# A change to a kernel

A Trainium2 kernel in raw Bass. Each change is traced through the code before it is run; then its result is given, and at the end why.

## The inputs

From the reference program:

~~~python
kernel_name = 'mk_gnn_resnorm_d4_gnn_r32_eda0b3'
~~~

The reference program's inputs, by name, type and shape:

~~~text
x: float32 [3125, 64]
src: int32 [100000]
dst: int32 [100000]
edge_attr_16: float32 [100000, 16]
edge_attr_64: float32 [100000, 64]
edge_attr_9: float32 [100000, 9]
edge_type_64: int32 [100000]
edge_weight1: float32 [100000, 1]
L0_gnn_W_l: float32 [64, 64]
L0_gnn_b_l: float32 [64]
L0_gnn_W_r: float32 [64, 64]
L0_gnn_b_r: float32 [64]
L0_gnn_W_e: float32 [16, 64]
L0_gnn_att: float32 [4, 16]
L0_gnn_bias: float32 [64]
L0_gnn_gamma: float32 [64]
L0_gnn_beta: float32 [64]
L1_gnn_Wq: float32 [64, 128]
L1_gnn_Cqk: float32 [64, 9, 128]
L1_gnn_Cv: float32 [64, 9, 128]
L1_gnn_k_w1: float32 [64, 64]
L1_gnn_k_b1: float32 [64]
L1_gnn_k_w2: float32 [64, 128]
L1_gnn_k_b2: float32 [128]
L1_gnn_v_w1: float32 [64, 64]
L1_gnn_v_b1: float32 [64]
L1_gnn_v_w2: float32 [64, 128]
L1_gnn_v_b2: float32 [128]
L1_gnn_W_out: float32 [128, 64]
L1_gnn_W_self: float32 [64, 64]
L1_gnn_gamma: float32 [64]
L1_gnn_beta: float32 [64]
L2_gnn_Wq: float32 [64, 64]
L2_gnn_bq: float32 [64]
L2_gnn_Wk: float32 [64, 64]
L2_gnn_bk: float32 [64]
L2_gnn_Wv: float32 [64, 64]
L2_gnn_bv: float32 [64]
L2_gnn_Wo: float32 [64, 64]
L2_gnn_bo: float32 [64]
L2_gnn_Wf: float32 [64, 64]
L2_gnn_bf: float32 [64]
L2_gnn_gamma: float32 [64]
L2_gnn_beta: float32 [64]
L3_gnn_basis: float32 [64, 64, 64]
L3_gnn_comp: float32 [64, 64]
L3_gnn_bias: float32 [64]
L3_gnn_res_w: float32 [64, 64]
L3_gnn_res_b: float32 [64]
L3_gnn_gamma: float32 [64]
L3_gnn_beta: float32 [64]
~~~

## The kernel

This version passes the check below. Parts that the changes do not touch are left out, as marked.

~~~python
import concourse.bass as bass
from concourse import mybir
from contextlib import ExitStack
F32 = mybir.dt.float32
I32 = mybir.dt.int32
BF16 = mybir.dt.bfloat16
F32R = mybir.dt.float32r
U16 = mybir.dt.uint16
ALU = mybir.AluOpType
ACT = mybir.ActivationFunctionType
AX = mybir.AxisListType
NODES, EDGES, D = 3125, 100000, 64
P = 128
K = 25
NP = NODES // K
NPAD = P * K
C = 8
J = 784
NCH = J // C
EPAD = P * J
RELS = 64
SH = 9
CH = 16
HEADS = [4, 8, 4, 4]
SUMS = [68, 136, 68, 64]
# ... lines 26 to 31 stand in the diff
    return 0 if t < PICK_FROM else (2, 1, 2, 1, 2)[(t - PICK_FROM) % 5]
PICKED = [(t, c) for t in range(NCH) for c in range(C - picks(t), C)]
PICK_AT = [sum(picks(q) for q in range(t)) for t in range(NCH)]
ROWS_AT = [sum(C - picks(q) for q in range(t % 4, t + 1, 4)) for t in range(NCH)]
assert len(PICKED) == 8 * BATCHES
BATCHES3 = 13
MASKS = RELS // 4
MASKED_CHUNKS = 88
LAST_MASK = [MASKED_CHUNKS * (i + 1) // BATCHES3 - 1 for i in range(BATCHES3)]
def masks_before(t):
    i = sum(last < t for last in LAST_MASK)
    if i == BATCHES3:
        return MASKS * BATCHES3
    begin = LAST_MASK[i - 1] + 1 if i else 0
    return MASKS * i + MASKS * (t - begin) // (LAST_MASK[i] + 1 - begin)
MASKS_AT = [masks_before(t) for t in range(NCH + 1)]
def columns_made():
    made, left = [0] * NCH, 0
    for t in range(NCH):
# ... lines 51 to 71 left out
def graph_kernel(nc, x, dst_shifted, src, ea16t, ea64t, ea9t, etype, ew, src8, type8, w64, we8, cfix, w1, w2, b1, b2, wout, vecs, basis,
# ... lines 73 to 83 left out
    relidx = dram("relidx", [P, J], I32)
# ... lines 85 to 89 left out
    def unique(name):
        uses[name] = uses.get(name, 0) + 1
        return name if uses[name] == 1 else f"{name}_{uses[name]}"
    top = ExitStack()
    with top:
        def sb(name, shape, dt=F32, ctx=top):
            return ctx.enter_context(nc.sbuf_tensor(unique(name), shape, dt))
# ... lines 97 to 108 left out
        END_AT = sb("END_AT", [P, K], I32)
        START_AT = sb("START_AT", [P, K], I32)
        FIRST_DST = sb("FIRST_DST", [P, 1], I32)
        CARRY_AT = sb("CARRY_AT", [P, 1], I32)
        PASS = sb("PASS", [P, 1])
        SC = [sb(f"SC{b}", [P, max(ROW), 1 + C]) for b in range(2)]
        SRC = sb("SRC", [P, J], I32)
        parked = top.enter_context(nc.semaphore("parked"))
# ... lines 117 to 121 left out
        def phase_semaphore(name):
            sem = nc.alloc_semaphore(unique(name))
# ... lines 124 to 131 left out
        class Steps:
            def __init__(self, eng, sem, base=0):
                self.eng, self.sem, self.base, self.n = eng, sem, base, 0
            def do(self, ins):
                ins.then_inc(self.sem, 1)
                self.n += 1
                return ins
            def wait(self, back=0):
                self.eng.wait_ge(self.sem, self.base + (self.n - back))
            def then(self, ins):
                self.do(ins)
# ... lines 143 to 154 left out
        def wait(eng, sem, value):
            if not isinstance(value, int) or value > 0:
                eng.wait_ge(sem, value)
                if eng is nc.sync and not isinstance(value, int):
                    eng.sem_inc(parked, 1)
# ... lines 160 to 166 left out
        spread_zeroed = top.enter_context(nc.semaphore("spread_zeroed"))
        carry_nulled = [top.enter_context(nc.semaphore(f"carry_nulled{l}")) for l in range(4)]
# ... lines 169 to 175 left out
        with ExitStack() as ctx:
            def s(name):
                return phase_semaphore(name)
            DSTX = sb("DSTX", [P, 2, J], I32, ctx)
            NEXT = sb("NEXT", [P, 2], I32, ctx)
            TYPES = sb("TYPES", [P, J], I32, ctx)
            RIDX = sb("RIDX", [P, J], I32, ctx)
            TH = sb("TH", [P, KT], I32, ctx)
# ... lines 184 to 186 left out
            AT_SEG = sb("AT_SEG", [P, KT], I32, ctx)
            GS = sb("GS", [P, KT, SEG], I32, ctx)
            ST = sb("ST", [P, 6, KT], F32, ctx)
            FB = ctx.enter_context(nc.psum_tensor(unique("FB"), [P, 512], F32))
            PR = [ctx.enter_context(nc.psum_tensor(unique(f"PR{b}"), [P, 512], F32)) for b in range(2)]
# ... lines 192 to 318 left out
        def project(weights, n_out, biases, tables, keep, spread_at=None, spread_tab=spread, width=64, relations=None, pieces=None):
            per = 512 // n_out
            units = [(k, min(per, K - k)) for k in range(0, K, per)]
            with ExitStack() as ctx:
# ... lines 323 to 330 left out
                PT = [ctx.enter_context(nc.psum_tensor(unique(f"PT{b}"), [P, 512], F32)) for b in range(2)]
                PO = [ctx.enter_context(nc.psum_tensor(unique(f"PO{b}"), [P, 512], F32)) for b in range(4)]
                if relations is not None:
                    whi_all, wlo_all = relations
                    BASIS = sb("BASIS", [64, P, 64], F32, ctx)
                    PW = [ctx.enter_context(nc.psum_tensor(unique(f"PW{b}"), [P, 512], F32)) for b in range(2)]
                    basis_in, rel_w, rel_hi, rel_lo = s("basis_in"), s("rel_w"), s("rel_hi"), s("rel_lo")
                if pieces is not None:
                    KV3, NODE_F = pieces
                    REST = sb("REST", [P, K, 128], F32, ctx)
                    NODE = sb("NODE", [P, K], I32, ctx)
# ... lines 342 to 346 left out
                with nc.Block() as block:
# ... lines 348 to 376 left out
                    def _(act):
                        for g, (k0, m) in enumerate(GROUPS):
                            act.wait_ge(t_done, g + 1)
                            nc.scalar.activation(XT[:, k0 * P:(k0 + m) * P], PT[g % 2][0:64, 0:m * P], ACT.Copy)\
                              .then_inc(t_copied, 1)
                        if pieces is not None:
                            act.wait_ge(m_copied, len(units))
                            nc.scalar.activation(KV3[:, :, 0, :], TAB[:, :, 0:128], ACT.Copy).then_inc(kv_high, 1)
                        if relations is not None:
                            for g in range(8):
                                if pieces is not None and g == 1:
                                    act.wait_ge(kv_rest, 1)
                                    nc.scalar.activation(KV3[:, :, 1, :], REST[:, :, :], ACT.Copy).then_inc(kv_middle, 1)
                                act.wait_ge(rel_w, g + 1)
                                nc.scalar.activation(whi_all[:, :, 8 * g:8 * g + 8],
                                                     PW[g % 2][:, :].rearrange("i (o r) -> i r o", o=8), ACT.Copy)\
                                  .then_inc(rel_hi, 1)
                    @block.vector
                    def _(v):
                        if doubles:
                            nc.vector.tensor_copy(XD[:, :, :], X[:, :, :].rearrange("p k f -> p (k f)").unsqueeze(2)
                                                  .to_broadcast([P, K * D, 2])).then_inc(doubled, 1)
                        for u, (k0, m) in enumerate(units):
                            v.wait_ge(m_done, u + 1)
                            nc.vector.tensor_tensor(
                                TAB[:, k0:k0 + m, :],
                                PO[u % 4][:, 0:m * n_out].rearrange("p (k n) -> p k n", k=m),
                                biases.unsqueeze(1).to_broadcast([P, m, n_out]), ALU.add).then_inc(m_copied, 1)
                        if keep is not None:
                            v.wait_ge(m_copied, len(units))
                            nc.vector.tensor_copy(KEEP[:, :, :], TAB[:, :, keep:keep + 64])\
# ... lines 408 to 414 stand in the diff
                              .then_inc(kv_rest, 1)
                        if relations is not None:
                            for g in range(8):
                                if pieces is not None and g == 2:
                                    v.wait_ge(kv_middle, 1)
                                    nc.vector.tensor_tensor(KV3[:, :, 2, :], REST[:, :, :], KV3[:, :, 1, :],
                                                            ALU.subtract).then_inc(kv_low, 1)
                                v.wait_ge(rel_hi, g + 1)
                                nc.vector.tensor_tensor(wlo_all[:, :, 8 * g:8 * g + 8],
                                                        PW[g % 2][:, :].rearrange("i (o r) -> i r o", o=8),
                                                        whi_all[:, :, 8 * g:8 * g + 8].bitcast(F32),
                                                        ALU.subtract).then_inc(rel_lo, 1)
                    @block.gpsimd
                    def _(pool):
                        if pieces is not None:
                            nc.gpsimd.iota(NODE[:, :], [[1, K]], base=0, channel_multiplier=K).then_inc(numbered, 1)
                        if spread_at is not None:
                            pool.wait_ge(spread_zeroed, 16 * BLANKS)
                            for k in range(K):
# ... lines 434 to 459 left out
        def project_relations(WHI, WLO, XG, xg_in):
            with ExitStack() as ctx:
# ... lines 462 to 467 left out
                PT = [ctx.enter_context(nc.psum_tensor(unique(f"PT{b}"), [P, 512], F32)) for b in range(2)]
                PO = [ctx.enter_context(nc.psum_tensor(unique(f"PO{b}"), [P, 512], F32)) for b in range(6)]
# ... lines 470 to 478 left out
                with nc.Block() as block:
# ... lines 480 to 533 left out
                    def _(act):
                        def high(g):
                            k0, m = GROUPS[g]
                            act.wait_ge(t_done, g + 1)
                            nc.scalar.activation(XT2[:, k0 * P:(k0 + m) * P], PT[g % 2][:, 0:m * P], ACT.Copy)\
                              .then_inc(t_high, 1)
                            nc.scalar.activation(XT[:, k0 * P:(k0 + m) * P], PT[g % 2][0:64, 0:m * P], ACT.Copy)\
# ... lines 541 to 543 left out
                        for u in range(0, K * 8, 2):
# ... lines 545 to 548 left out
                            nc.scalar.activation(YS[k % 3][:, g * 512:(g + 1) * 512], PO[u % 6][:, :], ACT.Copy)\
# ... lines 550 to 593 left out
        def row_view(tab, t):
            return tab.rearrange("(p j) f -> p j f", j=J)[:, bass.ds(t * C, C), :]
        def before(n, b):
            return n - (1 - b)
        class Edges:
            def __init__(self, ctx, layer, tables, indices, deep=2):
                self.layer, self.tables, self.indices, self.deep = layer, tables, indices, deep
                self.H, self.R = HEADS[layer], SUMS[layer]
                self.FE = self.H * CH
                self.weights = self.R > self.FE
                self.running_max = layer < 2
                self.ctx = ctx
                self.N_READY = (10, 8, 7, 7)[layer] + deep - 2
                H, R = self.H, self.R
                self.MS = [SC[b][:, R:R + H, :] for b in range(2)]
                self.IDX = {n: self.pair(f"IDX_{n}", [P, C], I32) for n in indices}
                self.G = [self.several(f"G{g}", [P, C, w]) for g, (_, w, _) in enumerate(tables)]
                if layer == 0:
# ... lines 612 to 617 stand in the diff
                    decays = ctx.enter_context(nc.psum_tensor(unique("DECAYS"), [P, 1024], F32))
                    self.DEC = [decays[:, 0:112 * (1 + C)].rearrange("p (r j) -> p r j", j=1 + C),
                                sb("DEC_REST", [P, R - 112, 1 + C], F32, ctx)]
                else:
                    self.DEC = self.pair("DEC", [P, R, 1 + C])
                self.OUT = self.several("OUT", [P, C, R + H])
                if layer == 0:
                    factors = self.bank("FACTORS")
                    self.EX = [factors[:, 2 * H * C * b:2 * H * C * (b + 1)]
                               .rearrange("p (a h j) -> p a h j", a=2, h=H) for b in range(2)]
                elif layer != 2:
                    self.EX = self.pair("EX", [P, 2, H, C])
                self.ARG = sb("ARG", [P, 2, H, C], F32, ctx)
                self.LG = sb("LG", [P, H, 1 + C], F32, ctx)
                self.BR = sb("BR", [P, H, 1 + C], F32, ctx)
                if layer != 1:
                    self.T1 = sb("T1", [P, C, self.FE], F32, ctx)
                self.idx_in = [self.sem(f"idx_in{b}") for b in range(2)]
                self.attr_in, self.stored = ([self.sem(f"{name}{d}") for d in range(deep)] for name in ("attr_in", "stored"))
                self.rows_in = [[self.sem(f"rows{g}_in{d}") for d in range(deep)] for g in range(len(tables))]
                self.ready, self.a_steps, self.b_steps = self.sem("ready"), self.sem("a_steps"), self.sem("b_steps")
                self.args_ready, self.exps_ready = self.sem("args_ready"), self.sem("exps_ready")
                self.decays_ready, self.scanned = self.sem("decays_ready"), self.sem("scanned")
                self.max_carried = self.sem("max_carried")
                if layer == 2:
                    self.sent = self.sem("sent")
                self.copied_out, self.weighted = self.sem("copied_out"), self.sem("weighted")
                if layer in (0, 2):
                    self.RAW = self.several("RAW", [P, C, 64])
                    if layer == 0:
# ... lines 648 to 657 stand in the diff
                    self.raw_turned, self.held, self.expanded = (self.sem("raw_turned"), self.sem("held"),
                                                                 self.sem("expanded"))
                    self.x_steps, self.first_in = self.sem("x_steps"), self.sem("first_in")
            def sem(self, name):
                return phase_semaphore(name)
            def pair(self, name, shape, dt=F32):
                return [sb(f"{name}{b}", shape, dt, self.ctx) for b in range(2)]
            def several(self, name, shape, dt=F32):
                return [sb(f"{name}{d}", shape, dt, self.ctx) for d in range(self.deep)]
            def place(self, t, n, b):
                return (b, n) if self.deep == 2 else (t % self.deep, t // self.deep)
            def wide(self, name, rows):
                two_banks = self.ctx.enter_context(nc.psum_tensor(unique(name), [P, 1024], F32))
                return two_banks[:, 0:rows * (1 + C)].rearrange("p (r j) -> p r j", j=1 + C)
            def bank(self, name):
                return self.ctx.enter_context(nc.psum_tensor(unique(name), [P, 512], F32))
            def constants(self, eng):
                fills = [(SC[1][:, 0:self.R, :], 0.0), (self.MS[1], NEG), (self.BR[:, :, :], NEG)]
                if self.running_max:
# ... lines 677 to 680 left out
                fills += [(self.OUT[d][:, :, self.R:], 0.0) for d in range(self.deep)]
# ... lines 682 to 693 left out
            def turn(self, act, t, n, b, first):
# ... lines 695 to 700 left out
                    else:
                        wait(act, self.expanded, t - 1)
                if self.layer == 0:
                    if first:
                        wait(act, self.first_in, 16)
                    carry = self.FIRST[:, :].unsqueeze(2) if first else self.XE[1 - b][:, :, C:C + 1]
                    nc.scalar.activation(self.XI[b][:, :, 0:1], carry, ACT.Copy)
                elif first:
                    wait(act, self.first_in, 16)
                    nc.scalar.activation(self.XI[b][:, :, 0:1], self.FIRST[:, :].unsqueeze(2), ACT.Copy)
                nc.scalar.activation(self.XI[b][:, :, 1:1 + C], self.RAW[d][:, :, :].rearrange("p j f -> p f j"),
                                     ACT.Copy).then_inc(self.raw_turned, 1)
                if self.layer == 2:
                    self.same_factors(act, t, b, first)
                else:
                    nc.scalar.activation(self.HOLD[b][:, :, 1:1 + C],
                                         SAME[:, bass.ds(t * C, C)].unsqueeze(1).to_broadcast([P, 64, C]),
                                         ACT.Copy).then_inc(self.held, 1)
            def expand(self, v, t, n, b, first):
                wait(v, self.raw_turned, t + 1)
                if self.layer == 2:
                    wait(v, self.decays_ready, t + 1)
                else:
                    wait(v, self.held, t + 1)
                flat = lambda ap: ap.rearrange("p f j -> p (f j)")
                nc.vector.tensor_tensor_scan(flat(self.XE[b][:, :, :]), flat(self.HOLD[b][:, 0:64, :]),
                                             flat(self.XI[b][:, :, :]), 0.0, ALU.mult, ALU.add)\
                    .then_inc(self.expanded, 1)
                wait(v, self.expanded, t + 1)
            def gathers(self, pool):
                def step(t, n, b, first, last):
                    wait(pool, self.idx_in[b], (n + 1) * (16 * len(self.indices)))
                    if not first:
                        if self.layer == 0:
                            wait(pool, self.weighted, t - 1)
                        else:
                            wait(pool, self.scanned, t - 1)
                    pool.sem_inc(parked, 1)
                    for c in range(C):
                        for g, (tab, _, which) in enumerate(self.tables):
                            pool.indirect_dma_start(
                                out=self.G[g][b][:, c, :], out_offset=None, in_=tab,
                                in_offset=bass.IndirectOffsetOnAxis(ap=self.IDX[which][b][:, c:c + 1], axis=0),
                            ).then_inc(self.rows_in[g][b], 16)
# ... lines 745 to 779 left out
            def sums(self, v, t, n, b, first, rows, weight=None):
                H, FE, R = self.H, self.FE, self.R
                st = Steps(v, self.b_steps, t * (1 if self.layer == 2 else 2))
                wait(v, self.decays_ready, (t + 1) * self.n_decays())
                if self.layer == 2:
                    wait(v, self.sent, t * 2 + 2)
                if weight is None:
                    w = self.EX[b][:, 1, :, :].unsqueeze(2).to_broadcast([P, H, CH, C])
                    ins = nc.vector.tensor_tensor(
                        self.MSG[:, 0:FE, 1:1 + C].rearrange("p (h c) j -> p h c j", c=CH),
                        rows.rearrange("p j (h c) -> p h c j", c=CH), w, ALU.mult)
                    if self.layer == 0:
                        ins.then_inc(self.weighted, 1)
                    else:
                        st.do(ins)
                    if self.layer == 0:
                        st.do(nc.vector.tensor_copy(self.MSG[:, FE:R, 1:1 + C], self.EX[b][:, 1, :, :]))
                else:
                    st.do(nc.vector.tensor_tensor(self.MSG[:, :, 1:1 + C], rows.rearrange("p j f -> p f j"),
                                                  weight.unsqueeze(1).to_broadcast([P, FE, C]), ALU.mult))
                if self.layer != 2:
                    st.do(nc.vector.tensor_copy(self.MSG[:, :, 0:1], SC[1 - b][:, 0:R, C:C + 1]))
# ... lines 802 to 805 left out
                nc.vector.tensor_tensor_scan(flat(SC[b][:, 0:R, :]), flat(self.DEC[b][:, :, :]),
                                             flat(self.MSG[:, :, :]), 0.0, ALU.mult, ALU.add)\
                    .then_inc(self.scanned, 1)
                wait(v, self.scanned, t + 1)
            def carry_maxima(self, act, t, b):
                nc.scalar.activation(self.LG[:, :, 0:1], self.MS[b][:, :, C:C + 1], ACT.Copy)\
# ... lines 812 to 814 left out
            def factors(self, act, t, n, b, first):
                H, FE, R = self.H, self.FE, self.R
                if self.layer == 2:
                    wait(act, self.scanned, t)
                    nc.scalar.activation(self.MSG[:, :, 0:1], SC[1 - b][:, 0:R, C:C + 1], ACT.Copy)\
                      .then_inc(self.sent, 1)
# ... lines 821 to 824 left out
                if self.running_max:
                    nc.scalar.activation(self.EX[b][:, :, :, :], self.ARG[:, :, :, :], ACT.Exp)\
# ... lines 827 to 830 left out
                    decay = self.EX[b][:, 0, :, :]
                    nc.scalar.activation(self.DEC[b][:, 0:FE, 1:1 + C].rearrange("p (h c) j -> p h c j", c=CH),
                                         decay.unsqueeze(2).to_broadcast([P, H, CH, C]), ACT.Copy)\
                      .then_inc(self.decays_ready, 1)
                    nc.scalar.activation(self.DEC[b][:, FE:R, 1:1 + C], decay, ACT.Copy)\
                      .then_inc(self.decays_ready, 1)
                    return
                if self.layer == 2:
                    nc.scalar.activation(self.XI[1 - b][:, :, 0:1], self.XE[b][:, :, C:C + 1], ACT.Copy)
                    nc.scalar.activation(self.EX[b][:, 1, :, :], self.ARG[:, 1, :, :], ACT.Exp, scale=1.0 / D ** 0.5)\
                      .then_inc(self.exps_ready, 1)
                    wait(act, self.exps_ready, t + 1)
                    nc.scalar.activation(self.MSG[:, FE:R, 1:1 + C], self.EX[b][:, 1, :, :], ACT.Copy)\
                      .then_inc(self.sent, 1)
                else:
                    self.same_factors(act, t, b, first)
            def same_factors(self, act, t, b, first):
# ... lines 848 to 850 left out
                nc.scalar.activation(self.DEC[b][:, :, 1:1 + C],
                                     SAME[:, bass.ds(t * C, C)].unsqueeze(1).to_broadcast([P, self.R, C]),
                                     ACT.Copy)\
                  .then_inc(self.decays_ready, 1)
            def store_rows(self, act, t, n, b, early):
                R, H = self.R, self.H
# ... lines 857 to 860 left out
                WD = R + H if self.running_max else R
                nc.scalar.activation(self.OUT[d][:, :, 0:WD], SC[b][:, 0:WD, 1:1 + C].rearrange("p r j -> p j r"),
                                     ACT.Copy).then_inc(self.copied_out, 1)
# ... lines 864 to 872 left out
        def edges_0():
            with ExitStack() as ctx:
# ... lines 875 to 878 left out
                HT = e.pair("HT", [P, 2, 512])
# ... lines 880 to 885 left out
                HID = ctx.enter_context(nc.psum_tensor(unique("HID"), [P, 1024], F32))
                WK = ctx.enter_context(nc.psum_tensor(unique("WK"), [P, 1024], F32))
# ... lines 888 to 895 left out
                with nc.Block() as block:
# ... lines 897 to 1000 left out
                    def _(act):
                        wait(act, e.ready, e.N_READY)
                        def breaks(t):
                            nc.scalar.activation(e.BR[:, :, 1:1 + C], BREAK[:, t * C:t * C + C].unsqueeze(1)
                                                 .to_broadcast([P, 4, C]), ACT.Copy).then_inc(broken, 1)
                        breaks(0)
                        def rectify(t, b):
# ... lines 1008 to 1010 left out
                            nc.scalar.activation(HT[b][:, :, :].rearrange("p a n -> p (a n)"), HID[:, :], ACT.Relu,
                                                 bias=B1[:, 0:1]).then_inc(rectified, 1)
                        def take_weights(t, n, b, half):
# ... lines 1014 to 1017 left out
                            nc.scalar.activation(WKV[d][:, 4 * half:4 * half + 4, :].rearrange("p c n -> p (c n)"),
                                                 WK[:, :], ACT.Copy).then_inc(wkv_out, 1)
# ... lines 1020 to 1040 left out
                    def _(v):
# ... lines 1042 to 1053 left out
                        def add_own(t, b):
                            wait(v, projected, t + 1)
                            nc.vector.tensor_tensor(T, T, e.XE[b][:, :, 1:1 + C].rearrange("p f j -> p j f"), ALU.add)\
# ... lines 1057 to 1070 left out
                            nc.vector.tensor_reduce(LG[:, :, 1:1 + C].rearrange("p h j -> p j h"),
                                                    T.rearrange("p j (h c) -> p j h c", c=CH), AX.X, ALU.add)\
                              .then_inc(proj_used, 1)
                            wait(v, proj_used, t + 1)
                            wait(v, broken, t + 1)
                            e.maxima(v, st, t, n, b, first)
                            assert st.n == 6, st.n
                        def step(t, n, b, first, last):
                            if first:
                                e.expand(v, 0, 0, 0, True)
                                add_own(0, 0)
                            logits(t, n, b, first)
                            if not last:
                                e.expand(v, t + 1, n + b, 1 - b, False)
                            e.sums(v, t, n, b, first, e.G[0][t % 4][:, :, :])
                            if not last:
                                add_own(t + 1, 1 - b)
                        all_chunks(step)
        def edges_2(src8_ap, KV3, NODE_F):
# ... lines 1090 to 1096 stand in the diff
                PICK, BACK = (ctx.enter_context(nc.psum_tensor(unique(name), [P, 8 * P], F32)) for name in ("PICK", "BACK"))
                narrowed, compared = e.sem("narrowed"), e.sem("compared")
                src8_in = [e.sem(f"src8_in{b}") for b in range(2)]
                read, taken, turned_back, placed = e.sem("read"), e.sem("taken"), e.sem("turned_back"), e.sem("placed")
                with nc.Block() as block:
                    @block.sync
                    def _(sp):
                        def load_sources(i):
                            wait(sp, narrowed, i - 1)
                            sp.dma_start(SRC8[i % 2][:, :], src8_ap[i:i + 1, :].to_broadcast([P, 8 * P]))\
                              .then_inc(src8_in[i % 2], 16)
                        load_sources(0)
                        def step(t, n, b, first, last):
                            e.load_spread(sp, t, n, b, first)
                            if t % 5 == 0 and t // 5 + 1 < BATCHES:
                                load_sources(t // 5 + 1)
                            if t >= 5:
                                e.send_rows(sp, t - 5)
                        all_chunks(step)
# ... lines 1116 to 1124 left out
                    def _(pe):
                        def pick(i, q):
                            wait(pe, compared, 5 * i + q + 1)
                            if q == 0:
                                wait(pe, taken, i)
                            for k in FIFTHS[q]:
                                for piece in range(3):
                                    for half in range(2):
                                        edges_ = slice(512 * half, 512 * half + 512)
                                        ins = nc.tensor.matmul(PICK[:, edges_], KV3[N, k, piece, :], HOT[N, k, edges_],
                                                               start=(k == 0 and piece == 0),
                                                               stop=(k == K - 1 and piece == 2))
                            ins.then_inc(read, 1)
                        def turn_back(i):
                            wait(pe, taken, i + 1)
                            wait(pe, placed, 5 * i)
                            for q in range(8):
                                ins = nc.tensor.transpose(BACK[:, q * P:(q + 1) * P], TURNED[:, q * P:(q + 1) * P],
                                                          IDENT[:, :])
                            ins.then_inc(turned_back, 1)
                        for i in range(BATCHES):
                            pick(i, 0)
                            pick(i, 1)
                            if i >= 1:
                                turn_back(i - 1)
                            for q in range(2, 5):
                                pick(i, q)
                        turn_back(BATCHES - 1)
                    @block.scalar
# ... lines 1154 to 1161 stand in the diff
                            nc.scalar.activation(TURNED[:, :], PICK[:, :], ACT.Copy).then_inc(taken, 1)
                        def place(t):
                            at, m = PICK_AT[t] % 8, picks(t)
                            wait(act, turned_back, PICK_AT[t] // 8 + 1)
                            wait(act, e.scanned, t - 3)
                            nc.scalar.activation(e.G[0][t % 4][:, C - m:C, :],
                                                 BACK[:, at * P:(at + m) * P].rearrange("p (c f) -> p c f", c=m),
                                                 ACT.Copy).then_inc(placed, 1)
                        narrow(0)
                        wait(act, e.ready, e.N_READY)
                        def step(t, n, b, first, last):
                            if first:
                                e.turn(act, t, n, b, True)
                            e.factors(act, t, n, b, first)
                            if not last:
                                e.turn(act, t + 1, n + b, 1 - b, False)
                            if t + 1 < NCH and picks(t + 1):
                                place(t + 1)
# ... lines 1180 to 1186 stand in the diff
                    def _(v):
                        def compare(at, ks):
                            i, q = divmod(at, 5)
                            if i < BATCHES:
# ... lines 1191 to 1197 stand in the diff
                        e.constants(nc.vector)
                        compare(0, FIFTHS[0])
                        compare(1, FIFTHS[1])
                        wait(v, e.ready, e.N_READY)
                        def scores(t, n, b, first):
                            st = Steps(v, e.a_steps, t * 2)
                            d = t % 4
                            wait(v, e.rows_in[0][d], ROWS_AT[t] * 16)
                            if picks(t):
                                wait(v, placed, t - PICK_FROM + 1)
                            st.then(nc.vector.tensor_tensor(e.T1[:, :, :], e.G[0][d][:, :, 0:64],
                                                            e.XE[b][:, :, 1:1 + C].rearrange("p f j -> p j f"),
                                                            ALU.mult))
                            st.then(nc.vector.tensor_reduce(e.LG[:, :, 0:C].rearrange("p h j -> p j h"),
                                                            e.T1[:, :, :].rearrange("p j (h c) -> p j h c", c=CH),
                                                            AX.X, ALU.add))
                            if not first:
                                wait(v, e.exps_ready, t)
                            nc.vector.tensor_scalar(e.ARG[:, 1, :, :], e.LG[:, :, 0:C], -5.0 * D ** 0.5, 5.0 * D ** 0.5,
# ... lines 1217 to 1225 left out
        def edges_3(WHI, WLO, XG, xg_in):
            with ExitStack() as ctx:
                e = Edges(ctx, 3, [(rel_tab, 64, "rel")], {}, 4)
                REL, rel_in = sb("REL", [P, J], I32, ctx), e.sem("rel_in")
# ... lines 1230 to 1233 left out
                CODE_OF, CODE_OF_F = sb("CODE_OF", [P, MASKS], I32, ctx), sb("CODE_OF_F", [P, MASKS], F32, ctx)
                TYPE8 = e.pair("TYPE8", [P, 8 * P], I32)
                UPPER, CODE = e.pair("UPPER", [P, 8 * P]), e.pair("CODE", [P, 8 * P])
                XM = [sb(f"XM{m}", [P, 8 * P], F32, ctx) for m in range(4)]
                TURNED = sb("TURNED", [P, 8 * P], F32, ctx)
                XT8, MADE = (ctx.enter_context(nc.psum_tensor(unique(name), [P, 1024], F32)) for name in ("XT8", "MADE"))
                BACK = e.bank("BACK")
# ... lines 1241 to 1247 left out
                with nc.Block() as block:
# ... lines 1249 to 1271 left out
                    def _(pe):
                        def turn(i):
                            wait(pe, doubled, i + 1)
                            wait(pe, masked, MASKS * i)
                            for q in range(8):
                                ins = nc.tensor.transpose(XT8[:, q * P:(q + 1) * P],
                                                          X2[:, q, :, :].rearrange("p a f -> p (a f)"), IDENT[:, :])
                            ins.then_inc(x_turned, 1)
                        def multiply(i, c):
                            wait(pe, masked, MASKS * i + c + 1)
                            for h in range(2):
                                ins = nc.tensor.matmul(MADE[:, h * 512:(h + 1) * 512],
# ... lines 1284 to 1286 left out
                            ins.then_inc(used, 1)
                        def turn_back(i):
                            wait(pe, taken, i + 1)
                            wait(pe, placed, 8 * i)
                            for q in range(8):
                                ins = nc.tensor.matmul(BACK[:, q * 64:(q + 1) * 64], TURNED[:, q * P:(q + 1) * P],
                                                       TWO[:, :], start=True, stop=True)
                            ins.then_inc(turned_back, 1)
# ... lines 1295 to 1305 left out
                    def _(act):
                        def double(i):
                            wait(act, x_turned, i)
                            nc.scalar.activation(X2[:, :, :, :], XG[:, 8 * i:8 * i + 8, :].unsqueeze(2)
                                                 .to_broadcast([P, 8, 2, 64]), ACT.Copy).then_inc(doubled, 1)
                        def place(t):
                            for j in range(MADE_AT[t], MADE_AT[t + 1]):
                                wait(act, turned_back, j // 8 + 1)
                                wait(act, e.scanned, t - 3)
                                nc.scalar.activation(e.G[0][t % 4][:, MADE_COLS[j][1], :],
                                                     BACK[:, j % 8 * 64:(j % 8 + 1) * 64], ACT.Copy)\
# ... lines 1317 to 1394 left out
        def edges_1():
            with ExitStack() as ctx:
                e = Edges(ctx, 1, [(x1_tab, 128, "src")], {})
                WKV = e.pair("WKV", [P, C, 256])
                Q = e.pair("Q", [P, C, 128])
                FIRST_Q = sb("FIRST_Q", [P, 128], F32, ctx)
                SAME_HERE = e.pair("SAME_HERE", [P, C])
                SHB, XF = e.pair("SHB", [P, 4, C * P]), e.pair("XF", [P, 4, C * P])
                SH_LAST, LAST = sb("SH_LAST", [P, C * P], F32, ctx), sb("LAST", [P, C * P], F32, ctx)
                RW = e.pair("RW", [P, C, 256])
                CF, CF_LAST = sb("CF", [P, 4, 256], F32, ctx), RW[1][:, 0, :]
                CF_HI, CF_LO = sb("CF_HI", [P, 256], F32R, ctx), sb("CF_LO", [P, 256], F32R, ctx)
                X4 = e.pair("X4", [P, C * P], F32R)
                ODD = sb("ODD", [P, 1], F32, ctx)
                odd, cf_hi, cf_lo, last_in = e.sem("odd"), e.sem("cf_hi"), e.sem("cf_lo"), e.sem("last_in")
                high, low, split, sent = e.sem("high"), e.sem("low"), e.sem("split"), e.sem("sent")
                XT = ctx.enter_context(nc.psum_tensor(unique("XT"), [P, C * P], F32))
                COLS = [ctx.enter_context(nc.psum_tensor(unique("COLS"), [P, 1024], F32)) for _ in range(2)]
# ... lines 1413 to 1422 left out
                with nc.Block() as block:
# ... lines 1424 to 1450 left out
                    def _(pool):
# ... lines 1452 to 1458 left out
                        def messages(t, n, b):
# ... lines 1460 to 1465 left out
                            nc.gpsimd.tensor_tensor(
                                e.MSG[:, 0:128, 1:1 + C].rearrange("p (h c) j -> p h c j", c=CH),
                                RW[b][:, :, 128:256].rearrange("p j (h c) -> p h c j", c=CH),
                                e.EX[b][:, 1, :, :].unsqueeze(2).to_broadcast([P, 8, CH, C]), ALU.mult)\
# ... lines 1470 to 1526 left out
                    def _(act):
                        def flags(t):
                            wait(act, q_expanded, t - 1)
                            nc.scalar.activation(SAME_HERE[t % 2][:, :], SAME[:, t * C:t * C + C], ACT.Copy)\
                              .then_inc(flagged, 1)
                        def split_last(t, b):
                            wait(act, made, t * 2 + 1)
                            wait(act, col_done, t * 2 - 2)
                            nc.scalar.activation(X4[b][:, :], LAST[:, :], ACT.Copy, scale=ODD[:, 0:1]).then_inc(high, 1)
                            wait(act, low, t + 1)
                            nc.scalar.activation(X4[b][:, :], LAST[:, :], ACT.Copy).then_inc(split, 1)
                        def send_weights(t, b):
                            nc.scalar.activation(e.MSG[:, :, 0:1], SC[1 - b][:, 0:136, C:C + 1], ACT.Copy)\
                              .then_inc(sent, 1)
                            nc.scalar.activation(e.MSG[:, 128:136, 1:1 + C], e.EX[b][:, 1, :, :], ACT.Copy)\
                              .then_inc(sent, 1)
                        def decays(t, b):
                            wait(act, e.exps_ready, t + 1)
                            wait(act, e.scanned, t)
                            decay = e.EX[b][:, 0, :, :]
                            nc.scalar.activation(e.DEC[0][:, :, 1:1 + C].rearrange("p (h c) j -> p h c j", c=CH),
                                                 decay[:, 0:7, :].unsqueeze(2).to_broadcast([P, 7, CH, C]), ACT.Copy)\
                              .then_inc(e.decays_ready, 1)
                            nc.scalar.activation(e.DEC[1][:, 0:CH, 1:1 + C],
                                                 decay[:, 7:8, :].to_broadcast([P, CH, C]), ACT.Copy)\
                              .then_inc(e.decays_ready, 1)
                            nc.scalar.activation(e.DEC[1][:, CH:CH + 8, 1:1 + C], decay, ACT.Copy)\
# ... lines 1554 to 1557 left out
                        nc.scalar.activation(CF_HI[:, :], CF_LAST, ACT.Copy).then_inc(cf_hi, 1)
# ... lines 1559 to 1561 left out
                        def step(t, n, b, first, last):
# ... lines 1563 to 1565 left out
                            nc.scalar.activation(e.BR[:, :, 1:1 + C], BREAK[:, t * C:t * C + C].unsqueeze(1)
                                                 .to_broadcast([P, 8, C]), ACT.Copy).then_inc(broken, 1)
# ... lines 1568 to 1587 left out
                    def _(v):
# ... lines 1589 to 1668 left out
                        def sums(t, n, b, first, beside):
                            wait(v, e.decays_ready, t * 3 + 3)
                            wait(v, e.scanned, t)
                            wait(v, sent, t * 2 + 2)
# ... lines 1673 to 1676 left out
                            nc.vector.tensor_tensor_scan(flat(SC[b][:, 112:136, :]), flat(e.DEC[1][:, :, :]),
                                                         flat(e.MSG[:, 112:136, :]), 0.0, ALU.mult, ALU.add)\
                              .then_inc(rest_scanned, 1)
                            beside(6)
                            nc.vector.tensor_tensor_scan(flat(SC[b][:, 0:112, :]), flat(e.DEC[0]),
                                                         flat(e.MSG[:, 0:112, :]), 0.0, ALU.mult, ALU.add)\
# ... lines 1683 to 1718 left out
        def finish_layer(layer):
            H, R, WD = HEADS[layer], SUMS[layer], ROW[layer]
            FE = H * CH
            has_weights = R > FE
# ... lines 1723 to 1725 left out
            with ExitStack() as ctx:
                def s(name):
                    return phase_semaphore(name)
                def bank(name):
                    return ctx.enter_context(nc.psum_tensor(unique(name), [P, 512], F32))
# ... lines 1731 to 1765 left out
                N = slice(0, NP)
# ... lines 1767 to 1771 left out
                with nc.Block() as block:
# ... lines 1773 to 1849 left out
                    def _(act):
# ... lines 1851 to 1853 left out
                        def merge_factors(g):
                            k0, m = MERGES[g]
                            act.wait_ge(merge_arg, g + 1)
                            for G in (GN, GC):
                                nc.scalar.activation(G[N, k0:k0 + m, R:WD], G[N, k0:k0 + m, R:WD], ACT.Exp)\
                                  .then_inc(merge_exp, 1)
                        def take_turned(g):
                            k0, m = GROUPS[g]
                            act.wait_ge(agg_t, g + 1)
                            nc.scalar.activation(
                                AT[0:FE, k0 * P:(k0 + m) * P].rearrange("p (k n) -> p k n", n=P)[:, :, N],
                                TP[g % 2][0:FE, 0:m * P].rearrange("p (k n) -> p k n", n=P)[:, :, N], ACT.Copy)\
# ... lines 1866 to 1899 left out
                    def _(v):
# ... lines 1901 to 1903 left out
                        for g in range(groups):
# ... lines 1905 to 1908 left out
                            if layer < 2:
                                m = SC[1][:, R + 4 * g:R + 4 * g + 4, C:C + 1]
# ... lines 1911 to 1940 left out
                        for g in range(groups):
# ... lines 1942 to 1946 left out
                            nv.tensor_copy(CROW[:, R + 4 * g:R + 4 * g + 4], CB[g][:, P:P + 64:CH])\
# ... lines 1948 to 1954 left out
                        def arguments(g):
                            k0, m = MERGES[g]
                            ks = slice(k0, k0 + m)
                            st.then(tt(MX[N, ks, :], GN[N, ks, R:WD], GC[N, ks, R:WD], ALU.max))
                            st.then(tt(GN[N, ks, R:WD], GN[N, ks, R:WD], MX[N, ks, :], ALU.subtract))
                            tt(GC[N, ks, R:WD], GC[N, ks, R:WD], MX[N, ks, :], ALU.subtract).then_inc(merge_arg, 1)
                        def merge(g):
# ... lines 1962 to 1965 left out
                            if layer < 2:
                                v.wait_ge(merge_exp, 2 * g + 2)
                                for G in (GN, GC):
                                    st.do(tt(G[N, ks, FE:R], G[N, ks, FE:R], G[N, ks, R:WD], ALU.mult))
                                st.wait()
                            if has_weights:
                                st.then(nv.scalar_tensor_tensor(out=MX[N, ks, :], in0=GN[N, ks, FE:R],
                                                                scalar=1.0 if layer == 2 else 1e-16,
                                                                in1=GC[N, ks, FE:R], op0=ALU.add, op1=ALU.add))
                                st.then(nv.reciprocal(MX[N, ks, :], MX[N, ks, :]))
                                st.then(tt(MX[N, ks, :], MX[N, ks, :], has.to_broadcast([NP, m, H]), ALU.mult))
                            if layer < 2:
                                for G in (GN, GC):
                                    st.do(tt(G[N, ks, R:WD], G[N, ks, R:WD], MX[N, ks, :], ALU.mult))
                                st.wait()
                                for G in (GN, GC):
                                    st.do(tt(by_head(G), by_head(G),
                                             G[N, ks, R:WD].unsqueeze(3).to_broadcast([NP, m, H, CH]), ALU.mult))
# ... lines 1984 to 1995 left out
                            total = tt(Y[N, ks, :], GN[N, ks, 0:64], over_nodes(vec(f"bias{layer}"))[:, ks, :], ALU.add)
# ... lines 1997 to 2100 left out
        NODE_F = sb("NODE_F", [P, K], F32, layer_2)
        project(wcol("Wk", "Wf"), 256, vec("bk", 4), [(kv_tab, 0, 128), (q2_tab, 128, 64)], 192,
                128, relations=(WHI, WLO), pieces=(KV3, NODE_F))
        end_phase()
        edges_2(src8, KV3, NODE_F)
# ... lines 2106 to 2110 left out
        xg_in = top.enter_context(nc.semaphore("xg_in"))
# ... lines 2112 to 2121 left out
def kernel(**inputs):
# ... lines 2123 to 2140 left out
    arrays = {
# ... lines 2142 to 2151 left out
        "src8": np.stack([padded(a["src"].astype(np.int32), EPAD).reshape(P, J)[:, t * C + c] for t, c in PICKED])
                .reshape(BATCHES, 8 * P),
# ... lines 2154 to 2178 left out
~~~

## The check

Each version is built for the chip and then run in the instruction-level simulator with its race detector on. The run must end, and the outputs must be finite and agree with the reference within bounds. A version can fail by a data race, a semaphore race, a deadlock, NaN or inf, wrong values, a read of memory that it has not written, or a refusal by the build. The simulator fills memory that was never written with NaN and refuses most reads of bytes that still belong to an earlier tile.

## Change 1, to the kernel above

~~~diff
--- before.py
+++ after.py
@@ -26,6 +26,7 @@
 ROW = [s + h for s, h in zip(SUMS, HEADS)]
 NEG = -1.0e30
 GROUPS = [(k, min(4, K - k)) for k in range(0, K, 4)]
+ID_BIAS = 4096.0
 PICK_FROM = 8
 BATCHES = (NCH - PICK_FROM) // 5
 def picks(t):
@@ -408,7 +409,7 @@
                               .then_inc(m_copied, 1)
                         if pieces is not None:
                             v.wait_ge(numbered, 1)
-                            nc.vector.tensor_copy(NODE_F[:, :], NODE[:, :])\
+                            nc.vector.tensor_scalar(NODE_F[:, :], NODE[:, :], ID_BIAS, None, ALU.add)\
                               .then_inc(numbered, 1)
                             v.wait_ge(kv_high, 1)
                             nc.vector.tensor_tensor(REST[:, :, :], TAB[:, :, 0:128], KV3[:, :, 0, :], ALU.subtract)\
@@ -612,6 +613,9 @@
                     turns = ctx.enter_context(nc.psum_tensor(unique("TURNS"), [P, 1024], F32))
                     rows_of = lambda n: turns[:, 0:n * (1 + C)].rearrange("p (r j) -> p r j", j=1 + C)
                     self.MSG, self.XI = rows_of(R), [rows_of(64)] * 2
+                elif layer == 2:
+                    three_banks = ctx.enter_context(nc.psum_tensor(unique("THREE_BANKS"), [P, 1536], F32))
+                    self.MSG = three_banks[:, 0:R * (1 + C)].rearrange("p (r j) -> p r j", j=1 + C)
                 else:
                     self.MSG = (self.wide("MSG", R) if layer > 1 else sb("MSG", [P, R, 1 + C], F32, ctx))
                 if layer == 1:
@@ -648,10 +652,10 @@
                         self.XE = self.pair("XE", [P, 64, 1 + C])
                     else:
                         self.XI = self.pair("XI", [P, 64, 1 + C])
-                        rows_and_factors = ctx.enter_context(nc.psum_tensor(unique("XE"), [P, 1024], F32))
-                        self.XE = [rows_and_factors[:, 0:64 * (1 + C)].rearrange("p (f j) -> p f j", j=1 + C)] * 2
-                        self.EX = [rows_and_factors[:, 640 + 64 * b:704 + 64 * b]
+                        self.XE = [three_banks[:, 640:640 + 64 * (1 + C)].rearrange("p (f j) -> p f j", j=1 + C)] * 2
+                        self.EX = [three_banks[:, 1280 + 64 * b:1344 + 64 * b]
                                    .rearrange("p (a h j) -> p a h j", a=2, h=H) for b in range(2)]
+                        self.IDS = ctx.enter_context(nc.psum_tensor(unique("IDS"), [P, 4 * P], F32))
                     self.HOLD = self.pair("HOLD", [P, 64, 1 + C]) if layer == 0 else self.DEC
                     self.FIRST = sb("FIRST", [P, 64], F32, ctx)
                     self.raw_in = [self.sem(f"raw_in{d}") for d in range(deep)]
@@ -1090,7 +1094,9 @@
             with ExitStack() as ctx:
                 e = Edges(ctx, 2, [(kv_tab, 128, "src")], {}, 4)
                 N = slice(0, NP)
-                SRC8, ID16 = e.pair("SRC8", [P, 8 * P], I32), e.pair("ID16", [P, 8 * P], U16)
+                SRC8, ID16 = e.pair("SRC8", [P, 8 * P], I32), sb("ID16", [P, 8 * P], U16, ctx)
+                packed = e.sem("packed")
+                IDS = e.IDS[:, :].bitcast(U16)
                 HOT = sb("HOT", [P, K, 8 * P], BF16, ctx)
                 FIFTHS = [range(5 * q, 5 * q + 5) for q in range(5)]
                 TURNED = sb("TURNED", [P, 8 * P], F32, ctx)
@@ -1154,8 +1160,10 @@
                     def _(act):
                         def narrow(i):
                             wait(act, src8_in[i % 2], (i // 2 + 1) * 16)
-                            wait(act, compared, 5 * (i - 1))
-                            nc.scalar.activation(ID16[i % 2][:, :], SRC8[i % 2][:, :], ACT.Copy).then_inc(narrowed, 1)
+                            wait(act, compared, 5 * i)
+                            nc.scalar.activation(ID16[:, :], SRC8[i % 2][:, :], ACT.Copy, bias=ID_BIAS).then_inc(packed, 1)
+                            wait(act, packed, i + 1)
+                            nc.scalar.activation(e.IDS[:, :], ID16[:, :].bitcast(F32), ACT.Copy).then_inc(narrowed, 1)
                         def take(i):
                             wait(act, read, 5 * i + 5)
                             wait(act, turned_back, i)
@@ -1180,7 +1188,7 @@
                             if t % 5 == 0 and 1 <= t // 5 <= BATCHES:
                                 take(t // 5 - 1)
                             e.store_rows(act, t, n, b, t < 4)
-                            if t % 5 == 1 and t // 5 + 1 < BATCHES:
+                            if t % 5 == 2 and t // 5 + 1 < BATCHES:
                                 narrow(t // 5 + 1)
                         all_chunks(step)
                     @block.vector
@@ -1191,7 +1199,7 @@
                                 wait(v, narrowed, i + 1)
                                 wait(v, read, 5 * (i - 1) + q + 1)
                                 for k in ks:
-                                    ins = nc.vector.tensor_scalar(HOT[N, k, :], ID16[i % 2][N, :], NODE_F[N, k:k + 1],
+                                    ins = nc.vector.tensor_scalar(HOT[N, k, :], IDS[N, :], NODE_F[N, k:k + 1],
                                                                   None, ALU.is_equal)
                                 if k == FIFTHS[q][-1]:
                                     ins.then_inc(compared, 1)
~~~

### Trace

1. The diff, hunk by hunk.
- New constant `ID_BIAS = 4096.0`.
- `project`: `NODE_F` becomes `NODE + 4096` through `tensor_scalar`; semaphore `numbered` as before.
- Layer 2 gets one PSUM tensor `THREE_BANKS` [P, 1536]; `MSG` is its columns 0 onward.
- `XE` moves to columns 640 onward, `EX` to 1280 onward; new PSUM tensor `IDS` [P, 512].
- `edges_2`: `ID16` becomes one buffer; new semaphore `packed`; `IDS` viewed as U16.
- `narrow`: waits `compared` at `5 * i`, adds the bias, then copies `ID16` as F32 into `e.IDS`.
- `narrow` is called at `t % 5 == 2`, no longer at 1.
- `compare` reads the PSUM view `IDS`.

2. PSUM count for layer 2. `THREE_BANKS` 3 banks, `IDS` 1, `PICK` 2, `BACK` 2: 8 of 8. Before: `MSG` 2, `XE` 2, `PICK` 2, `BACK` 2, also 8. `DEC` is `self.pair`, in SBUF. The printed allocations fit exactly. SBUF shrinks by one `ID16`, 2 KiB.

3. Layout. R = 68, 1 + C = 9. `MSG` covers 0 to 611 (banks 0 and 1). `XE` covers 640 to 1215 (banks 1 and 2). `EX[0]` is 1280 to 1343 and `EX[1]` 1344 to 1407 (bank 2), each 2·4·8 = 64 columns. No bytes overlap. New sharing: bank 1 holds `MSG` columns 512 to 611 and `XE` columns 640 to 1023. Rows FE:R = 64:68 of `MSG` are columns 576 to 611, and the carry column of rows 57 to 67 (513 upward) also lies in bank 1. The Trainium skill, PSUM — Partial Sum Buffer, states that two engines in one bank and quadrant at once collide even on disjoint columns, reads against reads included. So every ScalarE access to bank 1 must be ordered against every VectorE access there.

4. ScalarE accesses to bank 1, all in `factors(t)`:
(a) `MSG[:, :, 0:1]` write, after `wait(act, self.scanned, t)`, incrementing `sent`.
(b) `XI[1 - b][:, :, 0:1]` copied from `XE[b][:, :, C:C + 1]`, which reads banks 1 and 2. In the passing code it read banks of the old `XE` tensor only.
(c) `MSG[:, FE:R, 1:1 + C]` write, after `wait(act, self.exps_ready, t + 1)`, incrementing `sent`.
The wait before (b) stands in lines 821 to 824, left out. The Exp reads `ARG`, which VectorE writes at the end of `scores(t)`, so a wait on that write must precede the Exp.

5. VectorE accesses to bank 1: `expand` writes `XE`, `scores` reads `XE`, `sums` writes and reads `MSG`. Does (a) overlap `expand` or `scores`? `scanned` reaches t when the scan of `sums(t-1)` completes. From that moment ScalarE is free to issue (a) for chunk t. VectorE at the same moment passes `wait(v, self.scanned, t + 1)` of chunk t-1, that is value t, and goes on.
`XE[0]` and `XE[1]` are one region (`* 2`). `expand(t)` therefore comes after `scores(t-1)` and after copy (b) of chunk t-1, and before `scores(t)`.
The VectorE step order stands in lines 1217 to 1225, left out. In either order the T1 multiply of `scores(t)`, and possibly `expand(t)`, has to be placed against `sums(t-1)`.

6. Order A: `sums(t-1)`, then `scores(t)` (with `expand(t)` just before or after the sums). After `scanned` = t, the waits in `scores(t)` are `rows_in`, `placed`, `exps_ready` t and its own `a_steps`; `expand(t)` waits on `raw_turned` t+1, `decays_ready` t+1 and `expanded`. For t = 1: ScalarE step 0 runs `factors(0)`, then `turn(1)`, which raises `raw_turned` to 2 and `decays_ready` to 2. Write (a) of chunk 1 belongs to step 1, later in ScalarE's stream. None of VectorE's waits names `sent` at 2t+1 = 3. In the other direction, (a) waits only on `scanned` ≥ 1, which precedes the multiply of `scores(1)`. So (a) on bank 1 and the read of `XE` columns 640 to 1023 are released by the same event and nothing orders them. The same holds at t = 50 (`scanned` 50, `sent` 101) and t = 97.

7. Order B: `scores(t+1)` ahead of `sums(t)`. `expand(t+1)` needs `raw_turned` t+2 from `turn(t+1)`, which follows `factors(t)`, and `factors(t)` waited for `scanned` t. Then `expand(t+1)` and `scores(t+1)` follow (a) to (c) of chunk t, and (a) of chunk t+1 waits for `scanned` t+1, after both. In this order (a) is ordered. Copy (b) of chunk t+1 comes after that same `scanned` wait and is followed by `sent`, which `sums(t+1)` waits for at 2t+4. This order would be clean for bank 1. Is it consistent with the printed lines? `scores` has `wait(v, e.exps_ready, t)` before overwriting `ARG`. In order A this is already implied by `sums(t-1)` waiting on `sent` 2t, whose last increment follows `exps_ready` t. In order B, `scores(t)` precedes `sums(t-1)`, so `sums(t-1)` does not imply it. The four-deep `G`, `wait(act, e.scanned, t - 3)` and the earlier sharing of banks by `XE` and `EX` fit order B too. The finding of step 6 is thus conditional, and, unless another wait already implies it, the printed wait favours B.

8. Id values. `src` is 0 to 3124, so ids are 4096 to 7220, inside U16 and exact in fp32; `NODE_F` runs 4096 to 7224. The packed word has high half 0x1000 to 0x1C34: exponent 32 to 56, a normal finite float, so the F32 copy keeps the bits. The PSUM write is 4-byte, [P, 512] into one bank; the U16 read of 1024 elements is aligned. `compare` has one PSUM tensor input and an SBUF pointer scalar. The bias is a float on a Copy, an immediate. All operands are legal by the PSUM page.

9. Single buffers. `narrow(i)` waits `compared` ≥ 5i, so all five fifths of batch i-1 have read `IDS` before it is rewritten; `compare` waits `narrowed` ≥ i+1 before reading. `packed` ≥ i+1 orders the `ID16` write before its read. The rewrite of `ID16` in `narrow(i)` against the read in `narrow(i-1)`: `compared` 5i follows `narrowed` i, which closes it. `load_sources(i)` waits `narrowed` i-1, raised after the `SRC8` read through `packed`.

10. Deadlock? `narrow(1)` stands at ScalarE step 2 and needs `compared` 5. Two compares run before the loop, so one per step gives at = t+2: `compared` 5 at VectorE step 2, and at = 5 in step 3 needs `narrowed` 2. The position of `compare` in the step is left out. VectorE step 2 needs at most `factors` and `turn(3)` from ScalarE step 2, both ahead of `narrow`. `compare(4)` needs `read` ≥ 0. For i = 2: `narrow` at step 7 needs at = 9, needing `read` 5, from `pick(0, 4)`, free of ScalarE. Last: BATCHES = 18, `narrow(17)` at step 82 needs `compared` 85, at = 84. The printed waits form no cycle.

11. Weighing. No fault is certain from the printed lines. The riskiest new access is write (a) into bank 1 beside VectorE's `XE` traffic: a bank race under order A, closed under order B by `wait(act, self.scanned, t)` and `wait(v, self.raw_turned, t + 1)`. Second is the tight `compared` chain. The forecast is a pass, with a bank race the likeliest failure.

Verdict before the run: it passes the check (chance of passing: 60 in 100).

### Result

The version failed with a data race.

~~~text
PsumBankConflict: PSUM bank conflict (core 0): DVE WRITE(THREE_BANKS) and the earlier Activation WRITE(THREE_BANKS) both use PSUM bank 1, partitions 0-31, and nothing orders them: the earlier instruction is Activation instruction #2540 and engine DVE is only synchronized with Activation instructions through #2539.
Prior Instruction I-27224 : ACT Activation out=[dt.float32@THREE_BANKS_set:[[1536, 128], [9, 68]]] in=[dt.float32@SC1_set+8:[[1296, 128], [9, 68]], 0, 1, 0] func=ActivationFunctionType.Copy  update:S[sent_2]++1
Current Instruction I-29309 : DVE TensorScalarPtr wait:S[decays_ready_3]>=1 out=[dt.float32@THREE_BANKS_set+640:[[1536, 128], [1, 576]]] in=[dt.float32@DEC0_2_set:[[612, 128], [1, 576]], 0, dt.float32@XI0_set:[[576, 128], [1, 576]]] op0=AluOpType.mult reverse0=False op1=AluOpType.add reverse1=False apply_transpose=False is_tensor_scalar_addr=False is_scalar_tensor_tensor=True is_tensor_tensor_scan=True negate_second_output=False  update:S[expanded_2]++1
~~~

## Trying a fix

The later instruction is `expand(0)`: it writes `XE` from column 640 after `decays_ready` 1. The earlier one, Activation #2540, is write (a) of `factors(0)`, 68 carry columns of `MSG` from `SC1`. `turn(0)` raises `decays_ready` just before it, at #2539, and `wait(act, self.scanned, 0)` waits for nothing. Step 6 named this pair of streams but began at chunk 1; step 7 left chunk 0 out of order B. The new `self.XE` line put both regions into bank 1. For later chunks, if `scores(t)` follows `sums(t-1)`, as is likely, its read of `XE` races with (a) too. A repair can hold (a) until the multiply of `scores(t)` has completed: `a_steps` 2t + 1. That follows `expand(t)` in either order, so one wait covers every chunk.

~~~diff
--- before.py
+++ after.py
@@ -821,4 +821,5 @@
                 if self.layer == 2:
                     wait(act, self.scanned, t)
+                    wait(act, self.a_steps, t * 2 + 1)
                     nc.scalar.activation(self.MSG[:, :, 0:1], SC[1 - b][:, 0:R, C:C + 1], ACT.Copy)\
                       .then_inc(self.sent, 1)
~~~

After the multiply, VectorE touches only SBUF until `expand(t+1)`, which needs `raw_turned` from `turn(t+1)`, or `sums(t)`, which needs `sent`; both follow (a). The next `a_steps` increment follows the one counted. `scores(t)` needs `turn(t)` and `place(t)`, both issued before `factors(t)`, so no cycle appears. The remaining risks are the left-out VectorE order, the left-out wait before copy (b), and a second fault around `IDS` hidden by this early stop. Chance of passing: 82 in 100.

The patched version passed the check.

The pass confirms that the race is gone and that `a_steps` at 2t + 1 closes no cycle; it was not run on a chip. It leaves the race of later chunks untested, a guess at the left-out VectorE order. The forecast's "VectorE touches only SBUF" does not hold in order B: `sums(t-1)` runs after the multiply of `scores(t)` there and uses `MSG`, and `wait(act, self.scanned, t)` is what keeps it before (a). A `compare`, whose place in the step is left out, may also read `IDS`, in another PSUM bank. The patch cures the fault, keeps the whole change and gives up the carry copy's overlap with `expand` and the multiply.

## Why change 1 failed

The rule that decides the case is in the Trainium skill, PSUM — Partial Sum Buffer: two engines must not use one bank and quadrant at once, even on disjoint columns. Before the change `MSG` and `XE` were separate PSUM tensors, each with two banks of its own, so the carry copy and the scan of `expand` needed no order between them. On a chip harm is likely (not run): that page reports status 1004 and mostly dropped writes when such accesses overlap.

The trace in hindsight. Step 3 found the shared bank and step 5 asked the right question. Step 7 inferred a VectorE order from an `exps_ready` wait and never ran t = 0. The first trip needs little from the left-out lines: `expand(0)` must come before `scores(0)`, which reads its `XE`; the printed `wait` helper drops a value of 0; the printed ScalarE step puts `turn` before `factors`; and `expand` has no wait on `sent`. Copy (a) of chunk 0 and `expand(0)` are therefore unordered in either order, so "This order would be clean for bank 1" is false, and so are "In this order (a) is ordered" in step 7 and "closed under order B" in step 11.

Step 6 started at t = 1 and named mainly the multiply in `scores`; the pair met was the write in `expand`. For later chunks its finding stays conditional: the wait in the patched version is satisfiable in order A and in order B, so its pass does not tell them apart, and "the printed wait favours B" does not follow, since in order B too `expand(t)` waits for `raw_turned` t + 1 from `turn(t)`, which follows `factors(t-1)` and its Exp.

Step 11 ranked a bank race first among failures but made it hang on order A, and forecast a pass. The `compared` chain, its second worry, is unchanged in the patched version and did not deadlock. Step 8's upper end for `NODE_F`, 7224, is a harmless slip: `4096 + 25 * p + k` ends at 7220 on the 125 partitions of `N` and at 7295 on all 128.

To carry over. When PSUM regions used by different engines are packed into a shared bank, pair every access of one engine with every access of the other in the same bank and quadrant, and name the wait or chain of waits that orders them. Run trip 0 separately, since a wait for value 0 orders nothing.
